# A change to a kernel

A Trainium2 kernel in raw Bass. Each change is traced through the code before it is run; then its result is given, and at the end why.

## The inputs

From the reference program:

~~~python
kernel_name = 'mk_recurrent_d1_jaxref_r4_5c8bf4'
~~~

The reference program's inputs, by name, type and shape:

~~~text
L0_attn_x: float32 [8, 512, 256]
L0_attn_W1q: float32 [256, 256]
L0_attn_b1q: float32 [256]
L0_attn_W2q: float32 [256, 256]
L0_attn_b2q: float32 [256]
L0_attn_W1k: float32 [256, 256]
L0_attn_b1k: float32 [256]
L0_attn_W2k: float32 [256, 256]
L0_attn_b2k: float32 [256]
L0_attn_W1v: float32 [256, 256]
L0_attn_b1v: float32 [256]
L0_attn_W2v: float32 [256, 256]
L0_attn_b2v: float32 [256]
L0_attn_ln_w: float32 [256]
L0_attn_ln_b: float32 [256]
L0_ffn_W1: float32 [1024, 256]
L0_ffn_b1: float32 [1024]
L0_ffn_W2: float32 [256, 1024]
L0_ffn_b2: float32 [256]
~~~

## The kernel

This version passes the check below. Parts that the changes do not touch are left out, as marked.

~~~python
import concourse.bass as bass
from concourse import mybir
from contextlib import ExitStack
FP32 = mybir.dt.float32
FP32R = mybir.dt.float32r
ALU = mybir.AluOpType
ACT = mybir.ActivationFunctionType
P = 128
B, T, C = 8, 512, 256
F = 4 * C
TT = T // P
CK = C // P
FT = F // P
EPS = 1e-5
INV_SCALE = 1.0 / float((C * T) ** 0.5)
FULL = (("hi", "hi"), ("lo", "hi"), ("hi", "lo"))
AT_L1, AT_F1, AT_K, AT_V, AT_D, AT_Y0, AT_S, AT_Y1, AT_O = 0, 6, 14, 16, 18, 19, 20, 24, 28
FILLS, BANKS = 32, 8
AT_NONE = (26, 27)
AT_X0 = 2
S_COLS = [T - j * P for j in range(TT)]
S_AT = [sum(S_COLS[:j]) for j in range(TT)]
COL_B1, COL_B2, COL_F1 = 0, 6, 10
ROW_B2V, ROW_F2, ROW_LNW, ROW_LNB = range(4)
WARM_UP = 9
def gated_block(nc, x, x_t, x_norm_rows, w_qkv, w1t, w2t, cols, rows, out):
    ctx = ExitStack()
    with ctx:
        def sb(name, shape, dt=FP32):
            return ctx.enter_context(nc.sbuf_tensor(name, shape, dt))
        def sem(name):
            return ctx.enter_context(nc.semaphore(name))
        ident = sb("ident", [P, P])
        ones = sb("ones", [P, P])
        ones_r = sb("ones_r", [P, P], FP32R)
        causal = sb("causal", [P, P])
        neg_half = sb("neg_half", [P, TT])
# ... lines 38 to 43 left out
        w1q = sb("w1q", [P, CK, F], FP32R)
        w2q = sb("w2q", [P, FT, C], FP32R)
        abs_sum = sb("abs_sum", [P, 2])
        thr = sb("thr", [P, 2])
        neg_thr = sb("neg_thr", [P, 2])
        x_all = sb("x_all", [P, B, TT, C])
        xn = sb("xn", [P, TT, C])
        y = sb("y", [P, TT, C])
        gw = sb("gw", [P, TT, C])
        v32 = sb("v32", [P, TT, C])
        v = {"hi": sb("v_hi", [P, TT, C], FP32R), "lo": sb("v_lo", [P, TT, C], FP32R)}
        x_stats = sb("x_stats", [P, TT, 6])
        x_part = sb("x_part", [P, 4, TT])
        x_norm = sb("x_norm", [P, 2, TT])
        x_mean, x_rstd = x_norm[:, 0], x_norm[:, 1]
        x_var = sb("x_var", [P, TT])
# ... lines 60 to 75 left out
        s32 = sb("s32", [P, sum(S_COLS)])
        s = {"hi": sb("s_hi", [P, sum(S_COLS)], FP32R), "lo": sb("s_lo", [P, sum(S_COLS)], FP32R)}
        bank = [ctx.enter_context(nc.psum_tensor(f"bank{n}", [P, T], FP32)) for n in range(BANKS)]
        GAMMA = (bank[4][:, 0:1], bank[5][:, 0:1])
        FOLD_Z, FOLD_DW, FOLD_D = bank[7][:, 0:CK], bank[7][:, CK:2 * CK], bank[7][:, 2 * CK:2 * CK + 1]
        RAW1, RAW2 = B - 4, B - 2
        raw1 = x_all[:, RAW1:RAW1 + 2].rearrange("p a t c -> p (a t c)")
        raw2 = x_all[:, RAW2:RAW2 + 2].rearrange("p a t c -> p (a t c)")
        flags = s32[:, 0:F]
        abs_out = r["lo"][:, 0:4].rearrange("p a t -> p (a t)")
        x0_loaded = [sem(f"x0_loaded{h}") for h in range(2)]
        x_loaded, cols_loaded, rows_loaded = sem("x_loaded"), sem("cols_loaded"), sem("rows_loaded")
        qkv_loaded = [sem(f"qkv_loaded{n}") for n in range(6)]
        raw1_loaded, raw2_loaded = sem("raw1_loaded"), sem("raw2_loaded")
        ident_zero, consts_made, causal_filled = sem("ident_zero"), sem("consts_made"), sem("causal_filled")
        ones_rounded = sem("ones_rounded")
        w_hi_made, w_split, w2v_hi_made, w2v_split = (
            sem("w_hi_made"), sem("w_split"), sem("w2v_hi_made"), sem("w2v_split"))
        folded, fold_hi_made, fold_read = sem("folded"), sem("fold_hi_made"), sem("fold_read")
        abs_summed, gamma_summed, thr_made = sem("abs_summed"), sem("gamma_summed"), sem("thr_made")
        flags_made, w1_quantized, w2_quantized = sem("flags_made"), sem("w1_quantized"), sem("w2_quantized")
        x_stats_made, x_var_made, x_rstd_made, xn_made = (
            sem("x_stats_made"), sem("x_var_made"), sem("x_rstd_made"), sem("xn_made"))
        xT_summed, l1_summed, f1_summed, z_summed, d_summed, v_summed, y_summed, s_summed, o_summed = (
            sem(n) for n in ("xT_summed", "l1_summed", "f1_summed", "z_summed", "d_summed", "v_summed", "y_summed",
                             "s_summed", "o_summed"))
        l1_whole, f1_whole = sem("l1_whole"), sem("f1_whole")
        d_read, v_read, y_read, s_read, o_read = (
            sem(n) for n in ("d_read", "v_read", "y_read", "s_read", "o_read"))
        xT_loaded, x_norm_stored, x_norm_loaded = sem("xT_loaded"), sem("x_norm_stored"), sem("x_norm_loaded")
        xT_centred, xT_normalised = sem("xT_centred"), sem("xT_normalised")
        xT_hi_made, xT_split = sem("xT_hi_made"), sem("xT_split")
        g_split, r_split = sem("g_split"), sem("r_split")
# ... lines 109 to 116 left out
        STAGES = ((AT_L1, 6, g_split, 6, 0), (AT_F1, FT, r_split, FT, 0), (AT_K, 2, z_split, 2, 0),
# ... lines 118 to 120 left out
        def reading_of(at):
            if at in AT_NONE:
                at -= BANKS
            for first, fills, read, per_batch, before in STAGES:
                if first <= at < first + fills:
                    return read, per_batch, before + at - first + 1
        block = ctx.enter_context(nc.Block())
        @block.sync
        def _(sp):
            def load_x(b):
                sp.dma_start(x_all[:, b], x[b].rearrange("(t p) c -> p t c", p=P)).then_inc(x_loaded, 16)
            def load_square(n):
                sp.dma_start(raw_qkv[:, n], w_qkv[n].rearrange("(k p) c -> p k c", p=P)).then_inc(qkv_loaded[n], 16)
            sp.dma_start(x_all[:, 0, 0:2], x[0, 0:2 * P].rearrange("(t p) c -> p t c", p=P)).then_inc(x0_loaded[0], 16)
            load_square(3)
            load_square(4)
            load_square(0)
            load_square(1)
            sp.dma_start(raw1.rearrange("p (k f) -> p k f", k=CK),
                         w1t.rearrange("(k p) f -> p k f", p=P)).then_inc(raw1_loaded, 16)
            load_square(2)
            sp.dma_start(raw2.rearrange("p (f c) -> p f c", f=FT),
                         w2t.rearrange("(f p) c -> p f c", p=P)).then_inc(raw2_loaded, 16)
            load_square(5)
            for b in range(1, RAW1):
                if b > 1:
                    sp.wait_ge(x_loaded, 16 * b - 16)
                load_x(b)
            def load_xT(b):
                sp.dma_start(xT32, x_t[b].rearrange("(k p) t -> p k t", p=P)).then_inc(xT_loaded, 16)
            def spread_x_norm(b):
                sp.wait_ge(x_rstd_made, b + 1)
                sp.dma_start(x_norm_rows[b], x_norm[:]).then_inc(x_norm_stored, 16)
                sp.wait_ge(x_norm_stored, 16 * b)
                sp.dma_start(x_norm_all, x_norm_rows[b].rearrange("(o p) n t -> o (p n t)", o=1).broadcast_to((P, 2 * T))
                             ).then_inc(x_norm_loaded, 16)
            load_xT(1)
            sp.wait_ge(xT_summed, CK)
            spread_x_norm(1)
            sp.wait_ge(w1_quantized, 2)
            sp.wait_ge(w2_quantized, 2)
            with sp.Fori(RAW1, B) as b:
                sp.wait_ge(x_loaded, 16 * b - 16)
                load_x(b)
            def store(b, t, tiles, ready):
                sp.wait_ge(out_made, ready)
                sp.dma_start(out[b, t * P:(t + tiles) * P].rearrange("(t p) c -> p t c", p=P),
                             x_all[:, b, t:t + tiles]).then_inc(stored, 16)
            with sp.Fori(1, B - 1) as i:
                sp.wait_ge(gb_made, 2 * i)
                load_xT(i + 1)
                store(i - 1, 0, 2, 2 * i - 1)
                store(i - 1, 2, 2, 2 * i)
                spread_x_norm(i + 1)
            store(B - 2, 0, 2, 2 * B - 3)
            store(B - 2, 2, 2, 2 * B - 2)
            store(B - 1, 0, 2, 2 * B - 1)
            store(B - 1, 2, 1, 2 * B)
            store(B - 1, 3, 1, 2 * B + 1)
            sp.wait_ge(stored, 16 * (2 * B + 1))
        @block.gpsimd
        def _(pool):
            nc.gpsimd.memset(ident[:], 0.0).then_inc(ident_zero, 1)
            nc.gpsimd.memset(neg_half[:], -0.5).then_inc(consts_made, 1)
            pool.wait_ge(ident_zero, 1)
            nc.gpsimd.affine_select(out=ident[:], in_=ident[:], compare_op=ALU.not_equal, fill=1.0, base=0,
                                    pattern=[[-1, P]], channel_multiplier=1).then_inc(consts_made, 1)
            nc.gpsimd.memset(ones[:], 1.0).then_inc(consts_made, 1)
            nc.gpsimd.memset(causal[:], INV_SCALE).then_inc(causal_filled, 1)
            pool.wait_ge(causal_filled, 1)
            nc.gpsimd.affine_select(out=causal[:], in_=causal[:], compare_op=ALU.is_ge, fill=0.0, base=0,
                                    pattern=[[1, P]], channel_multiplier=-1).then_inc(consts_made, 1)
            def x_rstd_of(b):
                pool.wait_ge(x_var_made, b + 1)
                nc.gpsimd.tensor_tensor(x_rstd, x_var[:], neg_half[:], ALU.pow).then_inc(x_rstd_made, 1)
            pool.wait_ge(consts_made, 4)
            x_rstd_of(0)
            pool.wait_ge(qkv_loaded[5], 16)
            nc.gpsimd.tensor_copy(w["hi"][:, 4], raw_qkv[:, 5]).then_inc(w2v_hi_made, 1)
            pool.wait_ge(w2v_hi_made, 1)
            nc.gpsimd.tensor_tensor(w["lo"][:, 4], raw_qkv[:, 5], w["hi"][:, 4].bitcast(FP32),
                                    ALU.subtract).then_inc(w2v_split, 1)
            def xT_normalise(b):
                pool.wait_ge(xT_loaded, 16 * b)
                pool.wait_ge(x_norm_loaded, 16 * b)
                for k in range(CK):
                    half = xT32[:, k].rearrange("q (t p) -> q t p", t=TT)
                    nc.gpsimd.tensor_tensor(half, half, x_mean_all, ALU.subtract).then_inc(xT_centred, 1)
                    pool.wait_ge(xT_centred, CK * (b - 1) + k + 1)
                    nc.gpsimd.tensor_tensor(half, half, x_rstd_all, ALU.mult).then_inc(xT_normalised, 1)
            def batch(i, last=False):
                if not last:
                    x_rstd_of(i + 1)
                    xT_normalise(i + 1)
                pool.wait_ge(v_hi_made, i + 1)
                nc.gpsimd.tensor_tensor(v["lo"][:], v32[:], v["hi"][:].bitcast(FP32),
                                        ALU.subtract).then_inc(v_split, 1)
                def offset(t, tiles, n, gate):
                    part = slice(t, t + tiles)
                    pool.wait_ge(*gate)
                    nc.gpsimd.tensor_tensor(y[:, part], y[:, part], row[:, ROW_LNB:ROW_LNB + 1].broadcast_to((P, tiles, C)),
                                            ALU.mult).then_inc(gb_part, 1)
                    pool.wait_ge(gb_part, 2 * i + n)
                    nc.gpsimd.tensor_tensor(x_all[:, i, part], x_all[:, i, part], y[:, part],
                                            ALU.add).then_inc(gb_made, 1)
                def o_rstd_of(h):
                    half = slice(2 * h, 2 * h + 2)
                    pool.wait_ge(o_var_made, 2 * i + h + 1)
                    nc.gpsimd.tensor_tensor(o_rstd[:, half], o_var[:, half], neg_half[:, half],
                                            ALU.pow).then_inc(o_rstd_made, 1)
                if last:
                    pool.wait_ge(silu_made, 2 * i + 1)
                    nc.gpsimd.tensor_tensor(gw[:, 0:2], y[:, 0:2], row[:, ROW_LNW:ROW_LNW + 1].broadcast_to((P, 2, C)),
                                            ALU.mult).then_inc(last_gw_made, 1)
                    offset(0, 2, 1, (last_gw_made, 1))
                    offset(2, 1, 2, (gw_made, 2 * i + 1))
                    o_rstd_of(0)
                    offset(3, 1, 3, (gw_made, 2 * i + 2))
                else:
                    offset(0, 2, 1, (gw_made, 2 * i + 1))
                    offset(2, 2, 2, (gw_made, 2 * i + 2))
                    o_rstd_of(0)
                o_rstd_of(1)
            pool.wait_ge(rows_loaded, 16)
            batch(0)
            with pool.Fori(1, B - 1) as i:
                batch(i)
            batch(B - 1, last=True)
        @block.scalar
        def _(act):
            act.dma_start(x_all[:, 0, 2:4], x[0, 2 * P:T].rearrange("(t p) c -> p t c", p=P)).then_inc(x0_loaded[1], 16)
            act.dma_start(col[:], cols).then_inc(cols_loaded, 16)
            def weight_hi(n, raw):
                act.wait_ge(qkv_loaded[raw], 16)
                nc.scalar.copy(w["hi"][:, n], raw_qkv[:, raw]).then_inc(w_hi_made, 1)
            def abs_sum_of(n, raw, loaded):
                act.wait_ge(loaded, 16)
                if n:
                    act.wait_ge(abs_summed, n)
                nc.scalar.activation(abs_out, raw, ACT.Abs, accum_out=abs_sum[:, n:n + 1]).then_inc(abs_summed, 1)
            def xT_hi(b):
                act.wait_ge(f1_summed, 8 * b)
                for k in range(CK):
                    act.wait_ge(xT_normalised, CK * (b - 1) + k + 1)
                    nc.scalar.copy(xT["hi"][:, k], xT32[:, k]).then_inc(xT_hi_made, 1)
            weight_hi(0, 0)
            weight_hi(1, 1)
            act.dma_start(row[:], rows.rearrange("(o r) c -> o r c", o=1).broadcast_to((P, 4, C))).then_inc(rows_loaded, 16)
            for k in range(CK):
                act.wait_ge(xT_summed, k + 1)
                nc.scalar.copy(xT["hi"][:, k], bank[AT_X0 + k][:]).then_inc(xT_hi_made, 1)
            act.wait_ge(folded, 1)
            nc.scalar.copy(w["hi"][:, 3].rearrange("p k c -> p (k c)"), bank[6][:]).then_inc(fold_hi_made, 1)
            abs_sum_of(0, raw1, raw1_loaded)
            weight_hi(2, 2)
            act.wait_ge(cols_loaded, 16)
            def batch(i, first=False, last=False):
                for m in range(6):
                    act.wait_ge(l1_summed, 6 * i + m + 1)
                    b1 = col[:, COL_B1 + m:COL_B1 + m + 1]
                    pre = bank[(AT_L1 + m) % BANKS]
                    nc.scalar.activation(g["hi"][:, m], pre[:], ACT.Gelu, bias=b1)
                    nc.scalar.activation(pre[:], pre[:], ACT.Gelu, bias=b1).then_inc(l1_whole, 1)
                    if first and m == 2:
                        abs_sum_of(1, raw2, raw2_loaded)
                for f in range(FT):
                    act.wait_ge(f1_summed, 8 * i + f + 1)
                    if first and f == 0:
                        act.wait_ge(abs_summed, 2)
                    b1 = col[:, COL_F1 + f:COL_F1 + f + 1]
                    pre = bank[(AT_F1 + f) % BANKS]
                    nc.scalar.activation(r["hi"][:, f], pre[:], ACT.Relu, bias=b1)
                    nc.scalar.activation(pre[:], pre[:], ACT.Relu, bias=b1).then_inc(f1_whole, 1)
                if first:
                    act.wait_ge(fold_read, 1)
                for k in range(CK):
                    act.wait_ge(z_summed, 2 * i + k + 1)
                    nc.scalar.activation(z["hi"][:, k], bank[(AT_K + k) % BANKS][:], ACT.Identity,
                                         bias=z_bias[:, k:k + 1]).then_inc(z_hi_made, 1)
                if not last:
                    xT_hi(i + 1)
                act.wait_ge(v_read, 2 * i + 2)
                nc.scalar.copy(v["hi"][:], v32[:]).then_inc(v_hi_made, 1)
                def silu(t, tiles, ready):
                    act.wait_ge(y_read, ready)
                    nc.scalar.activation(y[:, t:t + tiles], y[:, t:t + tiles], ACT.Silu).then_inc(silu_made, 1)
                silu(0, 2, 3 * i + 1)
                for j in range(TT):
                    act.wait_ge(s_read, 4 * i + j + 1)
                    at = slice(S_AT[j], S_AT[j] + S_COLS[j])
                    nc.scalar.copy(s["hi"][:, at], s32[:, at]).then_inc(s_hi_made, 1)
                if not last:
                    silu(2, 2, 3 * i + 3)
                else:
                    silu(2, 1, 3 * i + 2)
                    silu(3, 1, 3 * i + 3)
# ... lines 317 to 321 left out
        def _(dve):
            STEPS = TT + 5
            HALF_STEPS = 2 + 5
            def aggregate(stats, part, mean, var, steps, ready, made, tiles=slice(0, TT)):
                even_mean, even_sq, odd_mean, odd_sq = (stats[:, tiles, n] for n in (1, 2, 4, 5))
                part, mean, var = part[:, :, tiles], mean[:, tiles], var[:, tiles]
                dve.wait_ge(steps, ready)
                nc.vector.tensor_tensor(part[:, 0], even_mean, odd_mean, ALU.add).then_inc(steps, 1)
                nc.vector.tensor_tensor(part[:, 1], even_mean, odd_mean, ALU.subtract).then_inc(steps, 1)
                nc.vector.scalar_tensor_tensor(part[:, 2], even_sq, C * EPS, odd_sq, ALU.add, ALU.add).then_inc(steps, 1)
                dve.wait_ge(steps, ready + 3)
                nc.vector.tensor_scalar(mean, part[:, 0], 0.5, None, ALU.mult).then_inc(steps, 1)
                nc.vector.scalar_tensor_tensor(part[:, 3], part[:, 1], 0.25, part[:, 1], ALU.mult, ALU.mult).then_inc(steps, 1)
                dve.wait_ge(steps, ready + 5)
                nc.vector.scalar_tensor_tensor(var, part[:, 2], 1.0 / C, part[:, 3], ALU.mult, ALU.add).then_inc(made, 1)
            def x_statistics(b, first=False, second=False):
                if not first:
                    dve.wait_ge(x_loaded, 16 * b)
                    if not second:
                        dve.wait_ge(x_norm_stored, 16 * b - 16)
                for t in range(TT):
                    if first and t % 2 == 0:
                        dve.wait_ge(x0_loaded[t // 2], 16)
                    nc.vector.bn_stats(x_stats[:, t], x_all[:, b, t]).then_inc(x_stats_made, 1)
                aggregate(x_stats, x_part, x_mean, x_var, x_stats_made, STEPS * b + TT, x_var_made)
            def x_normalise0():
                dve.wait_ge(x_rstd_made, 1)
                for t in range(TT):
                    nc.vector.tensor_scalar(xn[:, t], x_all[:, 0, t], x_mean[:, t:t + 1], x_rstd[:, t:t + 1],
                                            ALU.subtract, ALU.mult).then_inc(xn_made, 1)
            def xT_lo(b, src):
                for k in range(CK):
                    dve.wait_ge(xT_hi_made, 2 * b + k + 1)
                    nc.vector.tensor_tensor(xT["lo"][:, k], src[k], xT["hi"][:, k].bitcast(FP32),
                                            ALU.subtract).then_inc(xT_split, 1)
            x_statistics(0, first=True)
            x_normalise0()
            def split_weight(n):
                dve.wait_ge(w_hi_made, n + 1)
                nc.vector.tensor_tensor(w["lo"][:, n], raw_qkv[:, n], w["hi"][:, n].bitcast(FP32),
                                        ALU.subtract).then_inc(w_split, 1)
            split_weight(0)
            split_weight(1)
            xT_lo(0, [bank[AT_X0 + k][:] for k in range(CK)])
            dve.wait_ge(consts_made, 4)
            nc.vector.tensor_copy(ones_r[:], ones[:]).then_inc(ones_rounded, 1)
            def thresholds(n, total):
                dve.wait_ge(gamma_summed, n + 1)
                nc.vector.tensor_scalar(thr[:, n:n + 1], total, 0.5 / (C * F), 0.5 * EPS,
                                        ALU.mult, ALU.add).then_inc(thr_made, 1)
                nc.vector.tensor_scalar(neg_thr[:, n:n + 1], total, -0.5 / (C * F), -0.5 * EPS,
                                        ALU.mult, ALU.add).then_inc(thr_made, 1)
            def quantise(n, raw, quant, done):
                dve.wait_ge(thr_made, 2 * n + 2)
                for h in range(2):
                    part = slice(h * F, (h + 1) * F)
                    if n or h:
                        dve.wait_ge(done if h else w1_quantized, 1 if h else 2)
                    nc.vector.tensor_scalar(flags, raw[:, part], neg_thr[:, n:n + 1], None,
                                            ALU.is_lt).then_inc(flags_made, 1)
                    dve.wait_ge(flags_made, 2 * n + h + 1)
                    nc.vector.scalar_tensor_tensor(quant[:, part], raw[:, part], thr[:, n:n + 1], flags,
                                                   ALU.is_gt, ALU.subtract).then_inc(done, 1)
            dve.wait_ge(fold_hi_made, 1)
            nc.vector.tensor_tensor(w["lo"][:, 3].rearrange("p k c -> p (k c)"), bank[6][:],
                                    w["hi"][:, 3].rearrange("p k c -> p (k c)").bitcast(FP32),
                                    ALU.subtract).then_inc(fold_read, 1)
            split_weight(2)
            thresholds(0, GAMMA[0])
            quantise(0, raw1, w1q[:].rearrange("p a b -> p (a b)"), w1_quantized)
            dve.wait_ge(folded, 2)
            nc.vector.tensor_copy(z_bias[:], FOLD_Z)
            nc.vector.tensor_copy(d_const[:], FOLD_D)
            nc.vector.tensor_copy(d_weight[:], FOLD_DW).then_inc(fold_read, 1)
            dve.wait_ge(rows_loaded, 16)
            dve.wait_ge(cols_loaded, 16)
            def batch(i, first=False, last=False):
                if not (first or last):
                    x_statistics(i + 1)
                def g_lo(m):
                    dve.wait_ge(l1_whole, 6 * i + m + 1)
                    nc.vector.tensor_tensor(g["lo"][:, m], bank[(AT_L1 + m) % BANKS][:], g["hi"][:, m].bitcast(FP32),
                                            ALU.subtract).then_inc(g_split, 1)
                g_lo(0)
                g_lo(1)
# ... lines 407 to 409 left out
                nc.vector.tensor_scalar(e32[:], bank[(AT_L1 + 2) % BANKS][:], d_weight[:, 0:1], None,
                                        ALU.mult).then_inc(e_half, 1)
                g_lo(2)
                dve.wait_ge(l1_whole, 6 * i + 4)
                dve.wait_ge(e_half, i + 1)
                nc.vector.scalar_tensor_tensor(e32[:], bank[(AT_L1 + 3) % BANKS][:], d_weight[:, 1:2], e32[:],
                                               ALU.mult, ALU.add).then_inc(e_made, 1)
                g_lo(3)
                g_lo(4)
                g_lo(5)
                if first:
                    x_statistics(1, second=True)
                dve.wait_ge(e_made, i + 1)
                nc.vector.tensor_copy(e["hi"][:], e32[:]).then_inc(e_hi_made, 1)
                dve.wait_ge(e_hi_made, i + 1)
                nc.vector.tensor_tensor(e["lo"][:], e32[:], e["hi"][:].bitcast(FP32), ALU.subtract).then_inc(e_split, 1)
                if first:
                    thresholds(1, GAMMA[1])
                    quantise(1, raw2, w2q[:].rearrange("p a b -> p (a b)"), w2_quantized)
                for f in range(FT):
                    dve.wait_ge(f1_whole, 8 * i + f + 1)
                    nc.vector.tensor_tensor(r["lo"][:, f], bank[(AT_F1 + f) % BANKS][:], r["hi"][:, f].bitcast(FP32),
                                            ALU.subtract).then_inc(r_split, 1)
                for k in range(CK):
                    dve.wait_ge(z_hi_made, 2 * i + k + 1)
                    nc.vector.scalar_tensor_tensor(z["lo"][:, k], bank[(AT_K + k) % BANKS][:], z_bias[:, k:k + 1],
                                                   z["hi"][:, k].bitcast(FP32), ALU.add, ALU.subtract).then_inc(z_split, 1)
                for n in range(2):
                    dve.wait_ge(v_summed, 2 * i + n + 1)
# ... lines 439 to 448 left out
                def gate(t, tiles, n):
                    part = slice(t, t + tiles)
                    dve.wait_ge(silu_made, 2 * i + n)
                    nc.vector.tensor_tensor(gw[:, part], y[:, part], row[:, ROW_LNW:ROW_LNW + 1].broadcast_to((P, tiles, C)),
                                            ALU.mult).then_inc(gw_made, 1)
# ... lines 454 to 473 left out
                def s_lo(j):
                    dve.wait_ge(s_hi_made, 4 * i + j + 1)
                    at = slice(S_AT[j], S_AT[j] + S_COLS[j])
                    nc.vector.tensor_tensor(s["lo"][:, at], s32[:, at], s["hi"][:, at].bitcast(FP32),
                                            ALU.subtract).then_inc(s_split, 1)
# ... lines 479 to 486 left out
                def bn_stats(t):
                    dve.wait_ge(o_summed, 4 * i + t + 1)
                    nc.vector.bn_stats(o_stats[:, t], bank[(AT_O + t) % BANKS][:, 0:C]).then_inc(o_stats_made, 1)
                def centre(tiles):
                    for t in tiles:
                        nc.vector.scalar_tensor_tensor(gw[:, t], bank[(AT_O + t) % BANKS][:, 0:C], o_mean[:, t:t + 1],
                                                       gw[:, t], ALU.subtract, ALU.mult).then_inc(o_read, 1)
# ... lines 494 to 501 left out
                def statistics(h):
                    for t in (2 * h, 2 * h + 1):
                        bn_stats(t)
                    aggregate(o_stats, o_part, o_mean, o_var, o_stats_made, HALF_STEPS * (2 * i + h) + 2,
                              o_var_made, slice(2 * h, 2 * h + 2))
# ... lines 507 to 533 left out
        def _(pe):
            def claim(i, at, first=False):
                read, per_batch, count = reading_of((at - BANKS) % FILLS)
                if at >= BANKS:
                    pe.wait_ge(read, per_batch * i + count)
                elif not first:
                    pe.wait_ge(read, per_batch * (i - 1) + count)
                return bank[at % BANKS]
            def transpose_x0():
                for t in range(TT):
                    pe.wait_ge(xn_made, t + 1)
                    for k in range(CK):
                        last = nc.tensor.transpose(bank[AT_X0 + k][:, t * P:(t + 1) * P],
                                                   xn[:, t, k * P:(k + 1) * P], ident[:])
                        if t == TT - 1:
                            last.then_inc(xT_summed, 1)
            pe.wait_ge(consts_made, 4)
            for _ in range(WARM_UP):
                nc.tensor.matmul(bank[7][:, 0:P], ones[:], ident[:], start=True, stop=True)
            def split_product(dst, pairs, before_low=None):
                for n, (a, b) in enumerate(pairs):
                    if before_low and n == len(pairs) - CK:
                        pe.wait_ge(*before_low)
                    last = nc.tensor.matmul(dst, a, b, start=(n == 0), stop=(n == len(pairs) - 1))
                return last
            w2qT, w2kT = raw_qkv[:, 3], raw_qkv[:, 4]
            b2q, b2k = col[:, COL_B2:COL_B2 + CK], col[:, COL_B2 + CK:COL_B2 + 2 * CK]
            def fold_weights():
                for n in (3, 4):
                    pe.wait_ge(qkv_loaded[n], 16)
                for n in range(CK):
                    last = split_product(bank[6][:, n * C:(n + 1) * C],
                                         [(w2kT[:, k, n * P:(n + 1) * P], w2qT[:, k]) for k in range(CK)])
                last.then_inc(folded, 1)
            def fold_biases():
                pe.wait_ge(cols_loaded, 16)
                for n in range(CK):
                    split_product(FOLD_DW[:, n:n + 1], [(w2kT[:, k, n * P:(n + 1) * P], b2q[:, k:k + 1])
                                                        for k in range(CK)])
                    split_product(FOLD_Z[:, n:n + 1], [(w2qT[:, k, n * P:(n + 1) * P], b2k[:, k:k + 1])
                                                       for k in range(CK)])
                split_product(FOLD_D, [(b2q[:, k:k + 1].broadcast_to((P, P)), b2k[:, k:k + 1])
                                       for k in range(CK)]).then_inc(folded, 1)
            def sum_partitions(n):
                pe.wait_ge(abs_summed, n + 1)
                nc.tensor.matmul(GAMMA[n], ones[:], abs_sum[:, n:n + 1], start=True, stop=True).then_inc(gamma_summed, 1)
            def ffn_out(i, at, tiles):
                dst = claim(i, at)
                for n, t in enumerate(tiles):
                    last = split_product(dst[:, n * C:(n + 1) * C],
                                         [(r[part][:, f, t * P:(t + 1) * P], w2q[:, f])
                                          for part in ("lo", "hi") for f in range(FT)])
                last.then_inc(y_summed, 1)
            def batch(i, first=False):
                pe.wait_ge(xT_hi_made, 2 * i + 2)
                for m in range(6):
                    if first:
                        pe.wait_ge(w_split, m // 2 + 1)
                    dst = claim(i, AT_L1 + m, first)
                    h = slice((m % 2) * P, (m % 2 + 1) * P)
                    split_product(dst[:], [(w[a][:, m // 2, k, h], xT[b][:, k])
                                           for a, b in FULL for k in range(CK)],
                                  (xT_split, 2 * i + 2) if m == 0 else None).then_inc(l1_summed, 1)
                    if first and m == 1:
                        sum_partitions(0)
                    if first and m == 3:
                        pe.wait_ge(thr_made, 2)
                if first:
                    pe.wait_ge(fold_read, 2)
                    pe.wait_ge(w1_quantized, 2)
                for f in range(FT):
                    if first and f == 4:
                        pe.wait_ge(g_split, 6)
                        sum_partitions(1)
                    if first and f == 7:
                        pe.wait_ge(thr_made, 4)
                    dst = claim(i, AT_F1 + f, first)
                    split_product(dst[:], [(w1q[:, k, f * P:(f + 1) * P], xT[part][:, k])
                                           for part in ("lo", "hi") for k in range(CK)]).then_inc(f1_summed, 1)
                pe.wait_ge(g_split, 6 * i + 4)
                for n in range(CK):
                    dst = claim(i, AT_K + n)
                    h = slice(n * P, (n + 1) * P)
                    split_product(dst[:], [(w[a][:, 3, k, h], g[b][:, 2 + k])
                                           for a, b in FULL for k in range(CK)]).then_inc(z_summed, 1)
                pe.wait_ge(g_split, 6 * i + 6)
                if first:
                    pe.wait_ge(w2v_split, 1)
                for n in range(2):
                    dst = claim(i, AT_V + n)
                    for t in (2 * n, 2 * n + 1):
                        done = split_product(dst[:, (t % 2) * C:(t % 2 + 1) * C],
                                             [(g[a][:, 4 + k, t * P:(t + 1) * P], w[b][:, 4, k])
                                              for a, b in FULL for k in range(CK)])
                    done.then_inc(v_summed, 1)
                if first:
                    pe.wait_ge(ones_rounded, 1)
                pe.wait_ge(e_split, i + 1)
                split_product(claim(i, AT_D)[:], [(ones_r[:], e[part][:]) for part in ("lo", "hi")]).then_inc(d_summed, 1)
                pe.wait_ge(r_split, 8 * i + 8)
                if first:
                    pe.wait_ge(w2_quantized, 2)
                ffn_out(i, AT_Y0, (0, 1))
                pe.wait_ge(z_split, 2 * i + 2)
                for j in range(TT):
                    dst = claim(i, AT_S + j)
# ... lines 640 to 642 left out
                ffn_out(i, AT_Y1 + 1, (3,))
                pe.wait_ge(v_split, i + 1)
                for t in range(TT):
                    pe.wait_ge(s_split, 4 * i + t + 1)
                    dst = claim(i, AT_O + t)
                    split_product(dst[:, 0:C], [(s[a][:, S_AT[j] + (t - j) * P:S_AT[j] + (t - j + 1) * P], v[b][:, j])
                                                for a, b in FULL for j in range(t + 1)]).then_inc(o_summed, 1)
            fold_weights()
            transpose_x0()
            fold_biases()
            batch(0, first=True)
            with pe.Fori(1, B) as i:
                batch(i)
def kernel(**inputs):
# ... lines 657 to 659 left out
    def by_partition(name):
        return np.asarray(inputs[name]).reshape(-1, P).T
# ... lines 662 to 675 left out
    aps = {n: nc.dram_tensor(f"in_{n}", a.shape, FP32, kind="ExternalInput").ap() for n, a in arrays.items()}
    out = nc.dram_tensor("out", (B, T, C), FP32, kind="ExternalOutput").ap()
    x_norm_rows = nc.dram_tensor("x_norm_rows", (B, P, 2, TT), FP32, kind="Internal").ap()
# ... lines 679 to 683 left out
~~~

## The check

Each version is built for the chip and then run in the instruction-level simulator with its race detector on. The run must end, and the outputs must be finite and agree with the reference within bounds. A version can fail by a data race, a semaphore race, a deadlock, NaN or inf, wrong values, a read of memory that it has not written, or a refusal by the build. The simulator fills memory that was never written with NaN and refuses most reads of bytes that still belong to an earlier tile. The race detector takes semaphore waits and drains, with what follows from them, as order. Queue order serves between TensorE's matmuls and transposes, except in the row-tile case below; on another engine it does not order a compute instruction's write after an earlier compute instruction's read, whatever the distance. It also counts as data races, when nothing orders them, two engines on one PSUM bank and 32-partition quadrant, reads included; two matmuls from different row tiles of one tiling mode into one bank and quadrant; and two Pool instructions in which different Q7 cores both read or both write the same 16 partitions, the cores being counted from each operand's start partition. A wait on an engine's compute instruction covers its earlier compute instructions. Most reads of SBUF or PSUM bytes last written under another tensor's name are refused, padding included.

## Change 1, to the kernel above

~~~diff
--- before.py
+++ after.py
@@ -76,14 +76,15 @@
         s32 = sb("s32", [P, sum(S_COLS)])
         s = {"hi": sb("s_hi", [P, sum(S_COLS)], FP32R), "lo": sb("s_lo", [P, sum(S_COLS)], FP32R)}
         bank = [ctx.enter_context(nc.psum_tensor(f"bank{n}", [P, T], FP32)) for n in range(BANKS)]
-        GAMMA = (bank[4][:, 0:1], bank[5][:, 0:1])
+        GAMMA = (bank[7][:, 8:9], bank[7][:, 9:10])
         FOLD_Z, FOLD_DW, FOLD_D = bank[7][:, 0:CK], bank[7][:, CK:2 * CK], bank[7][:, 2 * CK:2 * CK + 1]
         RAW1, RAW2 = B - 4, B - 2
-        raw1 = x_all[:, RAW1:RAW1 + 2].rearrange("p a t c -> p (a t c)")
-        raw2 = x_all[:, RAW2:RAW2 + 2].rearrange("p a t c -> p (a t c)")
+        raw1 = x_all[:, RAW1:RAW1 + 2].rearrange("p a t c -> p (a t c)").rearrange("p (k f) -> p k f", k=CK)
+        raw2 = x_all[:, RAW2:RAW2 + 2].rearrange("p a t c -> p (a t c)").rearrange("p (f c) -> p f c", f=FT)
         flags = s32[:, 0:F]
+        less = gw[:].rearrange("p t c -> p (t c)").rearrange("p (f c) -> p f c", c=C)
         abs_out = r["lo"][:, 0:4].rearrange("p a t -> p (a t)")
-        x0_loaded = [sem(f"x0_loaded{h}") for h in range(2)]
+        x0_loaded = [sem(f"x0_loaded{t}") for t in range(TT)]
         x_loaded, cols_loaded, rows_loaded = sem("x_loaded"), sem("cols_loaded"), sem("rows_loaded")
         qkv_loaded = [sem(f"qkv_loaded{n}") for n in range(6)]
         raw1_loaded, raw2_loaded = sem("raw1_loaded"), sem("raw2_loaded")
@@ -94,8 +95,11 @@
         folded, fold_hi_made, fold_read = sem("folded"), sem("fold_hi_made"), sem("fold_read")
         abs_summed, gamma_summed, thr_made = sem("abs_summed"), sem("gamma_summed"), sem("thr_made")
         flags_made, w1_quantized, w2_quantized = sem("flags_made"), sem("w1_quantized"), sem("w2_quantized")
+        less_made, more_made, w2_rest_quantized = sem("less_made"), sem("more_made"), sem("w2_rest_quantized")
         x_stats_made, x_var_made, x_rstd_made, xn_made = (
             sem("x_stats_made"), sem("x_var_made"), sem("x_rstd_made"), sem("xn_made"))
+        x0_stats_made, x0_var_made, x0_rstd_made = (
+            [sem(f"{n}{h}") for h in range(2)] for n in ("x0_stats_made", "x0_var_made", "x0_rstd_made"))
         xT_summed, l1_summed, f1_summed, z_summed, d_summed, v_summed, y_summed, s_summed, o_summed = (
             sem(n) for n in ("xT_summed", "l1_summed", "f1_summed", "z_summed", "d_summed", "v_summed", "y_summed",
                              "s_summed", "o_summed"))
@@ -131,15 +135,16 @@
                 sp.dma_start(x_all[:, b], x[b].rearrange("(t p) c -> p t c", p=P)).then_inc(x_loaded, 16)
             def load_square(n):
                 sp.dma_start(raw_qkv[:, n], w_qkv[n].rearrange("(k p) c -> p k c", p=P)).then_inc(qkv_loaded[n], 16)
-            sp.dma_start(x_all[:, 0, 0:2], x[0, 0:2 * P].rearrange("(t p) c -> p t c", p=P)).then_inc(x0_loaded[0], 16)
+            sp.dma_start(x_all[:, 0, 0], x[0, 0:P]).then_inc(x0_loaded[0], 16)
+            sp.dma_start(x_all[:, 0, 2], x[0, 2 * P:3 * P]).then_inc(x0_loaded[2], 16)
             load_square(3)
             load_square(4)
             load_square(0)
             load_square(1)
-            sp.dma_start(raw1.rearrange("p (k f) -> p k f", k=CK),
+            sp.dma_start(raw1,
                          w1t.rearrange("(k p) f -> p k f", p=P)).then_inc(raw1_loaded, 16)
             load_square(2)
-            sp.dma_start(raw2.rearrange("p (f c) -> p f c", f=FT),
+            sp.dma_start(raw2,
                          w2t.rearrange("(f p) c -> p f c", p=P)).then_inc(raw2_loaded, 16)
             load_square(5)
             for b in range(1, RAW1):
@@ -149,7 +154,7 @@
             def load_xT(b):
                 sp.dma_start(xT32, x_t[b].rearrange("(k p) t -> p k t", p=P)).then_inc(xT_loaded, 16)
             def spread_x_norm(b):
-                sp.wait_ge(x_rstd_made, b + 1)
+                sp.wait_ge(x_rstd_made, b)
                 sp.dma_start(x_norm_rows[b], x_norm[:]).then_inc(x_norm_stored, 16)
                 sp.wait_ge(x_norm_stored, 16 * b)
                 sp.dma_start(x_norm_all, x_norm_rows[b].rearrange("(o p) n t -> o (p n t)", o=1).broadcast_to((P, 2 * T))
@@ -158,7 +163,8 @@
             sp.wait_ge(xT_summed, CK)
             spread_x_norm(1)
             sp.wait_ge(w1_quantized, 2)
-            sp.wait_ge(w2_quantized, 2)
+            sp.wait_ge(w2_quantized, 1)
+            sp.wait_ge(w2_rest_quantized, 1)
             with sp.Fori(RAW1, B) as b:
                 sp.wait_ge(x_loaded, 16 * b - 16)
                 load_x(b)
@@ -191,15 +197,29 @@
             nc.gpsimd.affine_select(out=causal[:], in_=causal[:], compare_op=ALU.is_ge, fill=0.0, base=0,
                                     pattern=[[1, P]], channel_multiplier=-1).then_inc(consts_made, 1)
             def x_rstd_of(b):
-                pool.wait_ge(x_var_made, b + 1)
+                pool.wait_ge(x_var_made, b)
                 nc.gpsimd.tensor_tensor(x_rstd, x_var[:], neg_half[:], ALU.pow).then_inc(x_rstd_made, 1)
             pool.wait_ge(consts_made, 4)
-            x_rstd_of(0)
+            for h in range(2):
+                half = slice(2 * h, 2 * h + 2)
+                pool.wait_ge(x0_var_made[h], 1)
+                nc.gpsimd.tensor_tensor(x_rstd[:, half], x_var[:, half], neg_half[:, half],
+                                        ALU.pow).then_inc(x0_rstd_made[h], 1)
             pool.wait_ge(qkv_loaded[5], 16)
             nc.gpsimd.tensor_copy(w["hi"][:, 4], raw_qkv[:, 5]).then_inc(w2v_hi_made, 1)
             pool.wait_ge(w2v_hi_made, 1)
             nc.gpsimd.tensor_tensor(w["lo"][:, 4], raw_qkv[:, 5], w["hi"][:, 4].bitcast(FP32),
                                     ALU.subtract).then_inc(w2v_split, 1)
+            def quantise_rest():
+                rest = slice(FT // 2, FT)
+                pool.wait_ge(thr_made, 4)
+                nc.gpsimd.tensor_scalar(less, raw2[:, rest], neg_thr[:, 1:2], None, ALU.is_lt).then_inc(less_made, 1)
+                nc.gpsimd.tensor_scalar(w2q[:, rest], raw2[:, rest], thr[:, 1:2], None, ALU.is_gt).then_inc(more_made, 1)
+                pool.wait_ge(less_made, 1)
+                pool.wait_ge(more_made, 1)
+                nc.gpsimd.tensor_tensor(w2q[:, rest], w2q[:, rest].bitcast(FP32), less,
+                                        ALU.subtract).then_inc(w2_rest_quantized, 1)
+            quantise_rest()
             def xT_normalise(b):
                 pool.wait_ge(xT_loaded, 16 * b)
                 pool.wait_ge(x_norm_loaded, 16 * b)
@@ -248,7 +268,8 @@
             batch(B - 1, last=True)
         @block.scalar
         def _(act):
-            act.dma_start(x_all[:, 0, 2:4], x[0, 2 * P:T].rearrange("(t p) c -> p t c", p=P)).then_inc(x0_loaded[1], 16)
+            act.dma_start(x_all[:, 0, 1], x[0, P:2 * P]).then_inc(x0_loaded[1], 16)
+            act.dma_start(x_all[:, 0, 3], x[0, 3 * P:T]).then_inc(x0_loaded[3], 16)
             act.dma_start(col[:], cols).then_inc(cols_loaded, 16)
             def weight_hi(n, raw):
                 act.wait_ge(qkv_loaded[raw], 16)
@@ -257,18 +278,18 @@
                 act.wait_ge(loaded, 16)
                 if n:
                     act.wait_ge(abs_summed, n)
-                nc.scalar.activation(abs_out, raw, ACT.Abs, accum_out=abs_sum[:, n:n + 1]).then_inc(abs_summed, 1)
+                nc.scalar.activation(abs_out, raw.rearrange("p a b -> p (a b)"), ACT.Abs, accum_out=abs_sum[:, n:n + 1]).then_inc(abs_summed, 1)
             def xT_hi(b):
                 act.wait_ge(f1_summed, 8 * b)
                 for k in range(CK):
                     act.wait_ge(xT_normalised, CK * (b - 1) + k + 1)
                     nc.scalar.copy(xT["hi"][:, k], xT32[:, k]).then_inc(xT_hi_made, 1)
             weight_hi(0, 0)
-            weight_hi(1, 1)
             act.dma_start(row[:], rows.rearrange("(o r) c -> o r c", o=1).broadcast_to((P, 4, C))).then_inc(rows_loaded, 16)
             for k in range(CK):
                 act.wait_ge(xT_summed, k + 1)
                 nc.scalar.copy(xT["hi"][:, k], bank[AT_X0 + k][:]).then_inc(xT_hi_made, 1)
+            weight_hi(1, 1)
             act.wait_ge(folded, 1)
             nc.scalar.copy(w["hi"][:, 3].rearrange("p k c -> p (k c)"), bank[6][:]).then_inc(fold_hi_made, 1)
             abs_sum_of(0, raw1, raw1_loaded)
@@ -281,7 +302,7 @@
                     pre = bank[(AT_L1 + m) % BANKS]
                     nc.scalar.activation(g["hi"][:, m], pre[:], ACT.Gelu, bias=b1)
                     nc.scalar.activation(pre[:], pre[:], ACT.Gelu, bias=b1).then_inc(l1_whole, 1)
-                    if first and m == 2:
+                    if first and m == 1:
                         abs_sum_of(1, raw2, raw2_loaded)
                 for f in range(FT):
                     act.wait_ge(f1_summed, 8 * i + f + 1)
@@ -334,65 +355,71 @@
                 nc.vector.scalar_tensor_tensor(part[:, 3], part[:, 1], 0.25, part[:, 1], ALU.mult, ALU.mult).then_inc(steps, 1)
                 dve.wait_ge(steps, ready + 5)
                 nc.vector.scalar_tensor_tensor(var, part[:, 2], 1.0 / C, part[:, 3], ALU.mult, ALU.add).then_inc(made, 1)
-            def x_statistics(b, first=False, second=False):
-                if not first:
-                    dve.wait_ge(x_loaded, 16 * b)
-                    if not second:
-                        dve.wait_ge(x_norm_stored, 16 * b - 16)
+            def x_statistics(b, second=False):
+                dve.wait_ge(x_loaded, 16 * b)
+                if not second:
+                    dve.wait_ge(x_norm_stored, 16 * b - 16)
                 for t in range(TT):
-                    if first and t % 2 == 0:
-                        dve.wait_ge(x0_loaded[t // 2], 16)
                     nc.vector.bn_stats(x_stats[:, t], x_all[:, b, t]).then_inc(x_stats_made, 1)
-                aggregate(x_stats, x_part, x_mean, x_var, x_stats_made, STEPS * b + TT, x_var_made)
+                aggregate(x_stats, x_part, x_mean, x_var, x_stats_made, STEPS * (b - 1) + TT, x_var_made)
+            def x_statistics0():
+                for h in range(2):
+                    for t in (2 * h, 2 * h + 1):
+                        dve.wait_ge(x0_loaded[t], 16)
+                        nc.vector.bn_stats(x_stats[:, t], x_all[:, 0, t]).then_inc(x0_stats_made[h], 1)
+                    aggregate(x_stats, x_part, x_mean, x_var, x0_stats_made[h], 2, x0_var_made[h],
+                              slice(2 * h, 2 * h + 2))
             def x_normalise0():
-                dve.wait_ge(x_rstd_made, 1)
-                for t in range(TT):
-                    nc.vector.tensor_scalar(xn[:, t], x_all[:, 0, t], x_mean[:, t:t + 1], x_rstd[:, t:t + 1],
-                                            ALU.subtract, ALU.mult).then_inc(xn_made, 1)
+                for h in range(2):
+                    dve.wait_ge(x0_rstd_made[h], 1)
+                    for t in (2 * h, 2 * h + 1):
+                        nc.vector.tensor_scalar(xn[:, t], x_all[:, 0, t], x_mean[:, t:t + 1], x_rstd[:, t:t + 1],
+                                                ALU.subtract, ALU.mult).then_inc(xn_made, 1)
             def xT_lo(b, src):
                 for k in range(CK):
                     dve.wait_ge(xT_hi_made, 2 * b + k + 1)
                     nc.vector.tensor_tensor(xT["lo"][:, k], src[k], xT["hi"][:, k].bitcast(FP32),
                                             ALU.subtract).then_inc(xT_split, 1)
-            x_statistics(0, first=True)
-            x_normalise0()
             def split_weight(n):
                 dve.wait_ge(w_hi_made, n + 1)
                 nc.vector.tensor_tensor(w["lo"][:, n], raw_qkv[:, n], w["hi"][:, n].bitcast(FP32),
                                         ALU.subtract).then_inc(w_split, 1)
+            x_statistics0()
+            x_normalise0()
             split_weight(0)
+            xT_lo(0, [bank[AT_X0 + k][:] for k in range(CK)])
             split_weight(1)
-            xT_lo(0, [bank[AT_X0 + k][:] for k in range(CK)])
-            dve.wait_ge(consts_made, 4)
-            nc.vector.tensor_copy(ones_r[:], ones[:]).then_inc(ones_rounded, 1)
             def thresholds(n, total):
                 dve.wait_ge(gamma_summed, n + 1)
                 nc.vector.tensor_scalar(thr[:, n:n + 1], total, 0.5 / (C * F), 0.5 * EPS,
                                         ALU.mult, ALU.add).then_inc(thr_made, 1)
                 nc.vector.tensor_scalar(neg_thr[:, n:n + 1], total, -0.5 / (C * F), -0.5 * EPS,
                                         ALU.mult, ALU.add).then_inc(thr_made, 1)
-            def quantise(n, raw, quant, done):
-                dve.wait_ge(thr_made, 2 * n + 2)
-                for h in range(2):
-                    part = slice(h * F, (h + 1) * F)
-                    if n or h:
-                        dve.wait_ge(done if h else w1_quantized, 1 if h else 2)
-                    nc.vector.tensor_scalar(flags, raw[:, part], neg_thr[:, n:n + 1], None,
-                                            ALU.is_lt).then_inc(flags_made, 1)
-                    dve.wait_ge(flags_made, 2 * n + h + 1)
-                    nc.vector.scalar_tensor_tensor(quant[:, part], raw[:, part], thr[:, n:n + 1], flags,
-                                                   ALU.is_gt, ALU.subtract).then_inc(done, 1)
+            def quantise(raw, quant, n, scratch, done):
+                nc.vector.tensor_scalar(scratch, raw, neg_thr[:, n:n + 1], None, ALU.is_lt).then_inc(flags_made, 1)
+                dve.wait_ge(flags_made, done[1])
+                nc.vector.scalar_tensor_tensor(quant, raw, thr[:, n:n + 1], scratch,
+                                               ALU.is_gt, ALU.subtract).then_inc(done[0], 1)
             dve.wait_ge(fold_hi_made, 1)
             nc.vector.tensor_tensor(w["lo"][:, 3].rearrange("p k c -> p (k c)"), bank[6][:],
                                     w["hi"][:, 3].rearrange("p k c -> p (k c)").bitcast(FP32),
                                     ALU.subtract).then_inc(fold_read, 1)
             split_weight(2)
-            thresholds(0, GAMMA[0])
-            quantise(0, raw1, w1q[:].rearrange("p a b -> p (a b)"), w1_quantized)
+            dve.wait_ge(consts_made, 4)
+            nc.vector.tensor_copy(ones_r[:], ones[:]).then_inc(ones_rounded, 1)
             dve.wait_ge(folded, 2)
             nc.vector.tensor_copy(z_bias[:], FOLD_Z)
             nc.vector.tensor_copy(d_const[:], FOLD_D)
             nc.vector.tensor_copy(d_weight[:], FOLD_DW).then_inc(fold_read, 1)
+            thresholds(0, GAMMA[0])
+            dve.wait_ge(thr_made, 2)
+            for h in range(2):
+                if h:
+                    dve.wait_ge(w1_quantized, 1)
+                part = slice(h * (F // 2), (h + 1) * (F // 2))
+                quantise(raw1[:, :, part], w1q[:, :, part], 0, flags.rearrange("p (k f) -> p k f", k=CK), (w1_quantized, h + 1))
+            x_statistics(1, second=True)
+            thresholds(1, GAMMA[1])
             dve.wait_ge(rows_loaded, 16)
             dve.wait_ge(cols_loaded, 16)
             def batch(i, first=False, last=False):
@@ -417,16 +444,16 @@
                 g_lo(3)
                 g_lo(4)
                 g_lo(5)
-                if first:
-                    x_statistics(1, second=True)
                 dve.wait_ge(e_made, i + 1)
                 nc.vector.tensor_copy(e["hi"][:], e32[:]).then_inc(e_hi_made, 1)
                 dve.wait_ge(e_hi_made, i + 1)
                 nc.vector.tensor_tensor(e["lo"][:], e32[:], e["hi"][:].bitcast(FP32), ALU.subtract).then_inc(e_split, 1)
-                if first:
-                    thresholds(1, GAMMA[1])
-                    quantise(1, raw2, w2q[:].rearrange("p a b -> p (a b)"), w2_quantized)
                 for f in range(FT):
+                    if first and f == 2:
+                        dve.wait_ge(thr_made, 4)
+                        dve.wait_ge(w1_quantized, 2)
+                        quantise(raw2[:, 0:FT // 2], w2q[:, 0:FT // 2], 1, flags.rearrange("p (f c) -> p f c", c=C),
+                                 (w2_quantized, 3))
                     dve.wait_ge(f1_whole, 8 * i + f + 1)
                     nc.vector.tensor_tensor(r["lo"][:, f], bank[(AT_F1 + f) % BANKS][:], r["hi"][:, f].bitcast(FP32),
                                             ALU.subtract).then_inc(r_split, 1)
@@ -539,8 +566,8 @@
                 elif not first:
                     pe.wait_ge(read, per_batch * (i - 1) + count)
                 return bank[at % BANKS]
-            def transpose_x0():
-                for t in range(TT):
+            def transpose_x0(tiles):
+                for t in tiles:
                     pe.wait_ge(xn_made, t + 1)
                     for k in range(CK):
                         last = nc.tensor.transpose(bank[AT_X0 + k][:, t * P:(t + 1) * P],
@@ -558,13 +585,9 @@
                 return last
             w2qT, w2kT = raw_qkv[:, 3], raw_qkv[:, 4]
             b2q, b2k = col[:, COL_B2:COL_B2 + CK], col[:, COL_B2 + CK:COL_B2 + 2 * CK]
-            def fold_weights():
-                for n in (3, 4):
-                    pe.wait_ge(qkv_loaded[n], 16)
-                for n in range(CK):
-                    last = split_product(bank[6][:, n * C:(n + 1) * C],
-                                         [(w2kT[:, k, n * P:(n + 1) * P], w2qT[:, k]) for k in range(CK)])
-                last.then_inc(folded, 1)
+            def fold_weights(n):
+                return split_product(bank[6][:, n * C:(n + 1) * C],
+                                     [(w2kT[:, k, n * P:(n + 1) * P], w2qT[:, k]) for k in range(CK)])
             def fold_biases():
                 pe.wait_ge(cols_loaded, 16)
                 for n in range(CK):
@@ -595,17 +618,17 @@
                                            for a, b in FULL for k in range(CK)],
                                   (xT_split, 2 * i + 2) if m == 0 else None).then_inc(l1_summed, 1)
                     if first and m == 1:
+                        fold_biases()
+                    if first and m == 3:
+                        pe.wait_ge(fold_read, 2)
                         sum_partitions(0)
-                    if first and m == 3:
-                        pe.wait_ge(thr_made, 2)
-                if first:
-                    pe.wait_ge(fold_read, 2)
-                    pe.wait_ge(w1_quantized, 2)
                 for f in range(FT):
-                    if first and f == 4:
-                        pe.wait_ge(g_split, 6)
+                    if first and f % (FT // 2) == 0:
+                        pe.wait_ge(w1_quantized, 2 * f // FT + 1)
+                    if first and f == 0:
+                        pe.wait_ge(fold_read, 1)
+                    if first and f == 1:
                         sum_partitions(1)
-                    if first and f == 7:
                         pe.wait_ge(thr_made, 4)
                     dst = claim(i, AT_F1 + f, first)
                     split_product(dst[:], [(w1q[:, k, f * P:(f + 1) * P], xT[part][:, k])
@@ -632,7 +655,8 @@
                 split_product(claim(i, AT_D)[:], [(ones_r[:], e[part][:]) for part in ("lo", "hi")]).then_inc(d_summed, 1)
                 pe.wait_ge(r_split, 8 * i + 8)
                 if first:
-                    pe.wait_ge(w2_quantized, 2)
+                    pe.wait_ge(w2_quantized, 1)
+                    pe.wait_ge(w2_rest_quantized, 1)
                 ffn_out(i, AT_Y0, (0, 1))
                 pe.wait_ge(z_split, 2 * i + 2)
                 for j in range(TT):
@@ -647,9 +671,12 @@
                     dst = claim(i, AT_O + t)
                     split_product(dst[:, 0:C], [(s[a][:, S_AT[j] + (t - j) * P:S_AT[j] + (t - j + 1) * P], v[b][:, j])
                                                 for a, b in FULL for j in range(t + 1)]).then_inc(o_summed, 1)
-            fold_weights()
-            transpose_x0()
-            fold_biases()
+            for n in (3, 4):
+                pe.wait_ge(qkv_loaded[n], 16)
+            fold_weights(0)
+            transpose_x0((0, 1))
+            fold_weights(1).then_inc(folded, 1)
+            transpose_x0((2, 3))
             batch(0, first=True)
             with pe.Fori(1, B) as i:
                 batch(i)
~~~

### Trace

1. The hunks in order.
- `GAMMA` moves from banks 4/5 to bank 7, columns 8 and 9. `raw1`/`raw2` become 3-D. New view `less` of `gw`, shape [P,4,256]. `x0_loaded` becomes four semaphores.
- New semaphores: `less_made`, `more_made`, `w2_rest_quantized`, `x0_*`.
- SP: per-tile x0 loads; `spread_x_norm` waits on `x_rstd_made >= b`; the reload of `x_all` waits on both w2 halves.
- Pool: `x_rstd_of` waits on `b`; batch-0 rstd in halves; `quantise_rest()` placed before `batch(0)`.
- ACT: per-tile loads; `weight_hi(1, 1)` moved later; `abs_sum_of(1)` at m == 1.
- DVE: `x_statistics0`, a new `quantise`; `x_statistics(1)` and `thresholds(1)` moved before `batch(0)`; half of w2 quantised at f == 2.
- PE: `fold_biases` at m == 1, `sum_partitions(0)` at m == 3, `sum_partitions(1)` at f == 1; prologue interleaved.

2. Counts after renumbering. `x_var_made` and `x_rstd_made` now start at batch 1, so batch b gives b. Pool waits on b, SP waits on b. `x_stats_made` gains STEPS = 9 per batch (4 bn_stats, 3 + 2 aggregate increments). For b = 1, ready = 4, then 7, then 9. For b = 2, ready = 13; for b = 7, 58. For the x0 halves, ready = 2, 5, 7. `flags_made` reaches 1 and 2 for w1, then 3 for w2, matching `done[1]`. All counts agree.

3. Is there a wait cycle in batch 0? DVE's `g_lo(0)` now comes after `thresholds(1)`, which needs `gamma_summed >= 2`, given at PE f == 1.
- PE l1 fills at = 0..5 have `first=True` and `at < BANKS`, so they wait on nothing in `claim`.
- m == 0 needs `xT_hi_made` 2, `w_split` 1 and `xT_split` 2, all from the DVE/ACT prologue.
- m == 3 waits on `fold_read >= 2`. DVE gives it after `folded >= 2`, which PE gives at m == 1. Before that DVE runs `split_weight(2)`, needing `w_hi_made` 3, which ACT gives after `abs_sum_of(0)` without any l1 result.
- f == 0 waits on `w1_quantized >= 1`, reached after `thresholds(0)`, fed at m == 3. at = 6 has no claim wait.
- f == 1: `sum_partitions(1)` needs `abs_summed >= 2`, which ACT gives after m == 1 (`l1_summed` 2, `raw2_loaded`).
- `thr_made >= 4` needs DVE past `x_statistics(1)`, which needs only `x_loaded >= 16`.
- f == 2 (at = 8) claims `g_split >= 1`; DVE is now in `batch(0)` and ACT has `l1_whole`.
- Pool blocks on `thr_made >= 4`, then gives `x_rstd_made` 1. SP's `spread_x_norm(1)` follows. PE needs nothing from these before `xT_hi(1)`. `w2v_split` comes earlier in Pool's stream.
- ACT's f loop needs `f1_summed`, which follows. DVE at f == 2 waits on `thr_made` 4 and `w1_quantized` 2, both its own.
The run can proceed; there is no deadlock.

4. Bank 7 as shared by PE and DVE. PE writes FOLD at m == 1; DVE reads it after `folded >= 2`. `sum_partitions(0)` waits on `fold_read >= 2`, attached to the last of the three copies, covering the earlier ones. DVE reads GAMMA[0] after `gamma_summed >= 1`. Does `sum_partitions(1)` collide with that read? At f == 0 PE waited on `w1_quantized >= 1`, a later DVE instruction, so it is ordered. The f == 1 fill of bank 7 follows `thr_made >= 4`. The `start=True` matmuls clear bits only, and each group is closed before the next opens. Bank 6: f == 0 follows `fold_read >= 2`, which covers DVE's read and, through `fold_hi_made`, ACT's. Banks 4/5 lose GAMMA, so the dropped `thr_made` 2 and `g_split` 6 waits guard nothing now.

5. Banks 2/3. l1 m == 2 overwrites bank 2; `xT_split >= 2` at m == 0 covers DVE's reads and, through `xT_hi_made`, ACT's. The interleaved `fold_weights(n)` groups are each complete within a call, in bank 6.

6. The moved `x_statistics(1, second=True)` rewrites `x_stats`, `x_part`, `x_mean`, `x_var`. Earlier DVE reads in `x_normalise0` are covered: `xn_made` → PE → `xT_summed` → ACT → `xT_hi_made` → DVE wait in `xT_lo`. Pool's reads of `x_var` are covered by `x0_rstd_made[h]`, waited on by DVE. Pool's write of `x_rstd` for b = 1 follows `x_var_made >= 1`, a later DVE instruction than those reads. In `x_statistics0` the halves touch disjoint tiles.

7. `flags` in `s32`. w1 halves: `raw1[:, :, part]` is [P,2,512], `flags` view [P,2,512]. h = 1 rewrites `flags` after `w1_quantized >= 1`; the w2 use after `w1_quantized >= 2`. Shapes there are [P,4,256] on all operands. PE f = 0..3 reads columns 0..511, f = 4 waits on count 2·4//8+1 = 2. DVE reading `raw1` is ordered through `raw1_loaded` → ACT → `abs_summed` → PE → `gamma_summed`; `raw2` likewise for DVE and, through `thr_made` 4, for Pool. The `r["lo"]` writes follow `abs_out` through `gamma_summed` 2.

8. `quantise_rest` on Pool. All operands are SBUF with 128 partitions from 0, so each core stays on its own 16. The two tensor_scalars write different tensors and only read shared bytes on the same cores. The subtract waits on both. `w2q[:, 4:8]` is disjoint from DVE's `w2q[:, 0:4]`. `less` is written under the name `gw` before it is read. Does DVE's `gate` overwrite `gw` while Pool reads it? `gate` in batch 0 follows `silu_made` ← `y_read` ← `y_summed`, and `ffn_out` follows `pe.wait_ge(w2_rest_quantized, 1)`; `y_bias` is left out. The printed ACT chain also closes it: `xT_hi(1)` waits on `xT_normalised`, a later Pool instruction, before `silu`. SP's reload of `x_all[6:8]` waits on both w2 halves.

9. Legality of the new Pool instructions. `tensor_scalar` with `is_gt` writes a float32r tile, and the tensor_tensor updates it in place through a bitcast. The Trainium skill does not say whether Pool accepts compare ops with a pointer scalar, or an intermediate float32r write; this remains open. The values 0, 1, −1 are exact, and (x > thr) − (x < −thr) equals the DVE formula.

10. `w_hi_made` order stays 0, 1, 2, and `w_split` order stays 0, 1, 2; m == 2 waits on 2. `ones_r` is still made before its use. Parts of batch, finish, kernel, s_scale and y_bias are left out and are not assumed.

11. Weighing. No cycle, race or count error follows from the printed lines. The riskiest new access is the reuse of bank 7 for GAMMA, closed by `pe.wait_ge(fold_read, 2)`, `pe.wait_ge(w1_quantized, ...)` at f == 0 and `pe.wait_ge(thr_made, 4)`. The remaining risk is a build refusal of the Pool compare instructions. The forecast is a pass.

Verdict before the run: it passes the check (chance of passing: 62 in 100).

### Result

The version passed the check. It also gave the right result on a Trainium2 chip.

## Why change 1 passed

A near version failed with a data race:

~~~text
PsumBankConflict: PSUM bank conflict (core 0): DVE READ(bank7) and the earlier PE WRITE(bank7) both use PSUM bank 7, partitions 0-31, and nothing orders them: the earlier instruction is PE instruction #56 and engine DVE is only synchronized with PE instructions through #43.
Prior Instruction I-1271 :  PE Matmult wait:S[abs_summed]>=1 out=[dt.float32@bank7_set+8:[[512, 128], [1, 1]]] in=[dt.float32@abs_sum_set:[[2, 128], [1, 1]], dt.float32@ones_set:[[128, 128], [1, 128]]] start_tensor_calc=True stop_tensor_calc=True tile_size=(128, 128) tile_position=(0, 0)  update:S[gamma_summed]++1
[cut]
~~~

From that version to this one:

~~~diff
--- before.py
+++ after.py
@@ -621,4 +621,5 @@
                         fold_biases()
                     if first and m == 3:
+                        pe.wait_ge(fold_read, 2)
                         sum_partitions(0)
                 for f in range(FT):
@@ -629,5 +630,4 @@
                     if first and f == 1:
                         sum_partitions(1)
-                        pe.wait_ge(fold_read, 2)
                         pe.wait_ge(thr_made, 4)
                     dst = claim(i, AT_F1 + f, first)
~~~

The riskiest place is bank 7. It already holds `FOLD_Z`, `FOLD_DW` and `FOLD_D` in columns 0 to 4, and now also `GAMMA` in columns 8 and 9. The rule is in the check, and the Trainium skill page "PSUM — Partial Sum Buffer" agrees. Two engines on one bank and quadrant collide even on disjoint columns, so they need an order.

`pe.wait_ge(fold_read, 2)` before `sum_partitions(0)` gives that order. The second increment sits on the `d_weight` copy, which covers the two earlier copies. `w1_quantized >= 1` orders DVE's `GAMMA[0]` read before `sum_partitions(1)`. `thr_made >= 4` orders its `GAMMA[1]` read before the f == 1 fill.

The near version had the `fold_read >= 2` wait only after `sum_partitions(1)`. In the message, I-1271 writes `bank7_set+8` and waits only on `abs_summed >= 1`, so it is `sum_partitions(0)`. Counting TensorE instructions gives 9 warm-up, 12 prologue, 12 for m = 0 and 1, and 10 for `fold_biases`, ending at #43, where `folded` reaches 2. Twelve more for m = 2 and 3 put the `GAMMA[0]` matmul at #56. DVE had waited only on `folded >= 2`. The DVE read is one of the three FOLD copies: they are DVE's only reads of bank 7 between its wait on `folded >= 2` (#43) and its wait on `gamma_summed >= 1` (#56). The printed part of the message does not say which of the three. The near version on a chip: not run.

The trace in hindsight. The forecast was right. Step 4 decided it: it tied `sum_partitions(0)` to `fold_read >= 2`, the wait whose late placement broke the near version. Step 3 showed that this wait closes no cycle. 

The result settles the doubt of step 9: the build accepted Pool's `is_lt` and `is_gt` with a pointer scalar and the float32r write into `w2q`, and the chip run gave the right result. In step 8 the chain through `y_read` rested on the left-out `y_bias`. The second chain, through `xT_normalised` and `silu_made`, closes the reuse of `gw` from printed lines.

To carry over. When a small matmul output moves into a PSUM bank that another engine reads, list every access to that bank in order. Check that each matmul waits, before it issues, on the last earlier read of the bank, even where the columns are disjoint.
